# A change to a kernel

A Trainium2 kernel in raw Bass. Each change is traced through the code before it is run; then its result is given, and at the end why.

## The inputs

From the reference program:

~~~python
kernel_name = 'mk_flamingo_gated_d2_seqx_r4_47b527'
~~~

The reference program's inputs, by name, type and shape:

~~~text
x: float32 [16, 128, 512]
ctx_2048: float32 [16, 128, 512]
mask_BxS2_bk0: bool [16, 128]
g_xattn: float32 [2]
g_ffn: float32 [2]
L0_xattn_norm_w: float32 [512]
L0_xattn_wq: float32 [512, 512]
L0_xattn_wk: float32 [512, 512]
L0_xattn_wv: float32 [512, 512]
L0_xattn_wo: float32 [512, 512]
L0_xattn_wg: float32 [512, 512]
L0_ffn_weight: float32 [512, 512]
L0_ffn_bias: float32 [512]
L1_ffn_gate_w: float32 [16, 512]
L1_ffn_expert_bias: float32 [16]
L1_ffn_w1: float32 [16, 512, 352]
L1_ffn_w2: float32 [16, 352, 512]
L1_ffn_w3: float32 [16, 512, 352]
L1_ffn_sw1: float32 [512, 704]
L1_ffn_sw2: float32 [704, 512]
L1_ffn_sw3: float32 [512, 704]
~~~

## The kernel

This version passes the check below. Parts that the changes do not touch are left out, as marked.

~~~python
from contextlib import ExitStack
import concourse.bass as bass
from concourse import mybir
ALU = mybir.AluOpType
ACT = mybir.ActivationFunctionType
AX = mybir.AxisListType
F32 = mybir.dt.float32
F32R = mybir.dt.float32r
BF16 = mybir.dt.bfloat16
U8 = mybir.dt.uint8
U32 = mybir.dt.uint32
I32 = mybir.dt.int32
P = 128
NB, S, D = 16, 128, 512
KC = D // P
GB = 4
NG = NB // GB
GT = GB * S
NH, HD = 16, 32
HQ = P // HD
SCALE0 = float(HD) ** -0.5
SCALE1 = float(S) ** -0.5
MASKED = -1.0e30
ROUND = 1.5 * 2.0 ** 23
E, I, TOPK = 16, 352, 4
# ... lines 26 to 30 left out
UT = 4
IC = [P, P, I - 2 * P]
class Count:
    def __init__(self, sem, per, credit=False, before=0):
        self.sem, self.per, self.base = sem, per, before + (per if credit else 0)
    def grant(self, eng):
        eng.sem_inc(self.sem, self.per)
    def wait(self, eng, trip, k, own=None):
        eng.wait_ge(self.sem, trip * self.per + (self.base + k))
        if own is not None:
            eng.sem_inc(own, 1)
def mm3(pe, out, lhs, rhs, first, last):
    pe.matmul(out, lhs(0), rhs(0), start=first, stop=False)
    pe.matmul(out, lhs(0), rhs(1), start=False, stop=False)
    return pe.matmul(out, lhs(1), rhs(0), start=False, stop=last)
def program(nc, x, ctx_in, mask, g_x, g_f, norm_w, wq, wk, wv, wo, wg, fw, fb,
            gate_w, ebias, w1, w2, w3, sw1, sw2, sw3, out):
    with ExitStack() as top:
        def sb(name, shape, dt=F32):
            return top.enter_context(nc.sbuf_tensor(name, shape, dt))
        X = sb("X", [P, NB, D])
        bst = sb("bst", [P, NB, 6])
        mean = sb("mean", [P, NB])
        rstd = sb("rstd", [P, NB])
        tmp16 = sb("tmp16", [P, 11, NB])
        identF = sb("identF", [P, P])
        identB = sb("identB", [P, P], BF16)
# ... lines 58 to 60 left out
        tg = sb("tg", [P, 4])
# ... lines 62 to 70 left out
def start_up(nc, c, x, g_x, g_f):
    with ExitStack() as st:
        def sem(name):
            return st.enter_context(nc.semaphore(name))
# ... lines 75 to 112 left out
def row_scale(pool, c, done, eps, ms_eps=None):
    t = c["tmp16"]
    bst = c["bst"]
    var = t[:, 10, :]
    n = 0
    def step(instr):
        nonlocal n
        n += 1
        instr.then_inc(done, 1)
        pool.wait_ge(done, n)
    step(pool.tensor_tensor(t[:, 6, :], bst[:, :, 1], bst[:, :, 4], ALU.add))
    step(pool.tensor_scalar(c["mean"][:, :], t[:, 6, :], 0.5, None, ALU.mult))
# ... lines 125 to 132 left out
        step(pool.tensor_tensor(c["rstd"][:, :], t[:, 0, :], c["nhalf"][:, :], ALU.pow))
# ... lines 134 to 139 left out
    step(pool.tensor_tensor(c["rstd"][:, :], t[:, 1, :], t[:, 5, :], ALU.mult))
    return n
def attention_heads(nc, c, ctx_in, mask, norm_w, wq, wk, wv, wo, wg):
    X, identF = c["X"], c["identF"]
    with ExitStack() as st:
        def sb(name, shape, dt=F32):
            return st.enter_context(nc.sbuf_tensor(name, shape, dt))
        def sem(name):
            return st.enter_context(nc.semaphore(name))
        def bank(name, n):
            return [st.enter_context(nc.psum_tensor(f"{name}{i}", [P, 512], F32)) for i in range(n)]
# ... lines 151 to 157 left out
        xn = sb("xn", [P, 2, D])
# ... lines 159 to 170 left out
        upd = sb("upd", [P, 2, D])
# ... lines 172 to 174 left out
        T, M, SC, O = bank("T", 2), bank("M", 2), bank("SC", 2), bank("O", 2)
# ... lines 176 to 183 left out
        with nc.Block() as block:
# ... lines 185 to 195 left out
                pool.tensor_scalar(hg[:, :], c["tg"][:, 0:1], 0.5, None, ALU.mult).then_inc(hg_ready, 1)
# ... lines 197 to 215 left out
            def _(act):
                act.wait_ge(nw_in, 16)
                act.wait_ge(hg_ready, 1)
                for n, (dst, _, normed) in enumerate(names):
                    for kc in range(KC):
                        f = KC * n + kc
                        act.wait_ge(w_tr, f + 1)
                        act.activation(dst[:, 0, kc, :], T[f % 2][:, :], ACT.Copy,
                                       scale=scale_of(normed, kc)).then_inc(w_hi, 1)
# ... lines 225 to 243 left out
        NQ = GB * HQ
# ... lines 245 to 266 left out
        T_KINDS, M_KINDS = ("xT", "cT", "pT", "oT"), ("q", "k", "v", "g", "oP")
        SPLIT, BY_ACT, BY_DVE = ("xT", "cT", "oT"), ("q", "k", "g"), ("v", "oP")
        def of(kinds, steps=None):
            return [s for s in (plan if steps is None else steps) if s[0] in kinds]
# ... lines 271 to 286 left out
        c_in = [sem(f"c_in{q}") for q in range(2)]
# ... lines 288 to 290 left out
        t_fill = Count(sem("t_fill"), len(of(T_KINDS)), True, 4)
        t_hi = Count(sem("t_hi"), len(of(T_KINDS)), True, 4)
        t_lo = Count(sem("t_lo"), len(of(SPLIT)), True, 4)
        m_fill = Count(sem("m_fill"), len(of(M_KINDS)), True, 2 * KC)
        m_act = Count(sem("m_act"), len(of(BY_ACT)), True, 2 * KC)
        m_dve = Count(sem("m_dve"), len(of(BY_DVE)), True)
        s_fill = Count(sem("s_fill"), NQ)
# ... lines 298 to 303 left out
        added = Count(sem("added"), GB, True)
        HG = GB // 2
        GC = HG * S
        def tile_of(g, grp, j):
            return ((g + 1) * GB) % NB + j if grp == 2 else g * GB + grp * HG + j
        with nc.Block() as block:
            @block.sync
            def _(sp):
                def load(par, tile):
                    sp.dma_start(CT[:, par, :, :], ctx_in[bass.ds(tile, HG)].rearrange("b p d -> p b d"))\
                        .then_inc(c_in[par], 16)
# ... lines 315 to 323 left out
            def _(pool):
                added.grant(pool)
                def add(b):
# ... lines 327 to 334 left out
                def transposes(s, g, n):
                    kind = s[0]
                    bk = T[(n - 1) % 2]
                    if kind == "xT":
                        src = lambda k: xn[:, s[2] % 2, k * P:(k + 1) * P]
                    elif kind == "cT":
                        src = lambda k: CT[:, s[1] % 2, s[2], k * P:(k + 1) * P]
                    elif kind == "pT":
                        src = lambda k: pr[:, s[1] % 2, k, :]
                    else:
                        src = lambda k: o[:, s[1] % 2, k * P:(k + 1) * P]
                    for k in range(KC):
                        i = pe.transpose(bk[:, k * P:(k + 1) * P], src(k), identF[:, :])
                    i.then_inc(t_fill.sem, 1)
# ... lines 349 to 442 left out
            def _(act):
                t_hi.grant(act)
                m_act.grant(act)
                def evac(s, n):
                    kind, src = s[0], (T if s[0] in T_KINDS else M)[(n - 1) % 2][:, :]
                    if kind in ("xT", "cT"):
                        dst = (xT if kind == "xT" else cT)[:, s[1] % 2, 0, :, s[2] * S:(s[2] + 1) * S]
                        act.activation(dst, src.rearrange("p (k t) -> p k t", k=KC), ACT.Copy).then_inc(t_hi.sem, 1)
                    elif kind == "pT":
                        act.activation(pT[:, s[1] % 2, :, :].rearrange("p j m -> p (j m)"), src, ACT.Copy).then_inc(t_hi.sem, 1)
                    elif kind == "oT":
                        act.activation(oT[:, 0, :, :].rearrange("p k t -> p (k t)"), src, ACT.Copy).then_inc(t_hi.sem, 1)
                    elif kind == "g":
                        act.activation(gs[:, s[1] % 2, :], src, ACT.Tanh, scale=0.5).then_inc(m_act.sem, 1)
# ... lines 457 to 460 left out
                for s in prologue:
                    if s[0] in T_KINDS:
                        tf += 1
                        t_fill.wait(act, 0, tf - 4)
                        evac(s, tf)
                    else:
                        mf += 1
                        m_fill.wait(act, 0, mf - 2 * KC)
                        evac(s, mf)
                with act.Fori(0, NG) as g:
                    tf = mf = 0
                    for s in plan:
                        kind = s[0]
                        if kind in T_KINDS:
                            tf += 1
                            t_fill.wait(act, g, tf)
                            if kind in ("xT", "cT"):
                                if s[1] == 1:
                                    m_fill.wait(act, g, at(M_KINDS, ("g", -1)))
                                else:
                                    m_fill.wait(act, g, at(M_KINDS, ("g", HG - 1)))
                            elif kind == "pT":
                                pv.wait(act, g, s[1] - 1)
                            else:
                                m_fill.wait(act, g, at(M_KINDS, ("oP", s[1] - 1)))
                            evac(s, tf)
                        elif kind in M_KINDS:
# ... lines 488 to 490 left out
                            m_fill.wait(act, g, mf)
# ... lines 492 to 496 left out
                        elif kind == "S":
# ... lines 498 to 500 left out
                            act.activation(pp, pp, ACT.Exp, scale=SCALE0).then_inc(p_exp.sem, 1)
            @block.vector
            def _(dve):
                for s_ in (t_lo, m_dve, s_out, o_norm):
                    s_.grant(dve)
                def norm(tile, j):
                    dve.tensor_scalar(xn[:, j % 2, :], X[:, tile, :], c["mean"][:, bass.ds(tile, 1)],
                                      c["rstd"][:, bass.ds(tile, 1)], ALU.subtract, ALU.mult).then_inc(x_norm.sem, 1)
                def lo(s, n):
# ... lines 510 to 516 left out
                    dve.tensor_tensor(lo_, src, hi_.bitcast(F32), ALU.subtract).then_inc(t_lo.sem, 1)
                def mask_row(tile, b):
                    dve.tensor_scalar(mrow[:, b:b + 1, :], mask_all[:, bass.ds(tile, 1), :],
                                      -1.0, -MASKED, ALU.add, ALU.mult).then_inc(mrow_ready.sem, 1)
# ... lines 521 to 531 left out
                with dve.Fori(0, NG) as g:
                    tf = mf = 0
                    def stats(b):
                        added.wait(dve, g, b + 1, c["passed_dve"])
                        dve.bn_stats(c["bst"][:, g * GB + b, :], X[:, g * GB + b, :])
                    for s in plan:
                        kind = s[0]
                        if kind == "xT":
                            j = s[2]
                            t_fill.wait(dve, g, at(T_KINDS, ("xT", 1, j)) if s[1] == 2 else 0)
# ... lines 542 to 547 left out
                        elif kind in M_KINDS:
# ... lines 549 to 552 left out
                            m_fill.wait(dve, g, mf)
                            if kind == "v":
                                pv.wait(dve, g, (b - 1) * HQ)
                                dve.tensor_scalar(va[:, b % 2, :, 0:HD],
                                                  M[(mf - 1) % 2][:, :].rearrange("p (h d) -> p h d", h=NH),
                                                  mcol[:, bass.ds(g * GB + b, 1)], None, ALU.mult).then_inc(m_dve.sem, 1)
                            else:
                                m_act.wait(dve, g, at(BY_ACT, ("g", b)))
                                added.wait(dve, g, b - 1)
                                dve.scalar_tensor_tensor(out=upd[:, b % 2, :], in0=gs[:, b % 2, :], scalar=1.0,
                                                         in1=M[(mf - 1) % 2][:, :], op0=ALU.add, op1=ALU.mult)\
# ... lines 564 to 566 left out
                        elif kind == "S":
                            n = s[1]
                            s_fill.wait(dve, g, n + 1)
                            sc = SC[n % 2][:, :].rearrange("p (j m) -> p j m", j=HQ)
                            dve.tensor_reduce(mx[:, n % 2, :], sc, AX.X, ALU.max).then_inc(s_max.sem, 1)
                            s_max.wait(dve, g, n + 1)
                            t_fill.wait(dve, g, at(T_KINDS, ("pT", n - 2)))
                            dve.tensor_tensor(pr[:, n % 2, :, :], sc, mx[:, n % 2, :].unsqueeze(2).to_broadcast([P, HQ, S]),
                                              ALU.subtract).then_inc(s_out.sem, 1)
                            if n % HQ == HQ - 1:
                                mask_row(tile_of(g, 2, n // HQ), n // HQ)
                        elif kind == "on":
                            n = s[1]
                            b, half = n // 2, n % 2
                            pv.wait(dve, g, 2 * n + 2)
                            ov = O[half][:, 0:2 * HQ * (HD + 1)].rearrange("p (r j d) -> p r j d", r=2, j=HQ)
                            dve.reciprocal(rs[:, half, :, :], ov[:, :, :, HD]).then_inc(o_rec.sem, 1)
                            o_rec.wait(dve, g, n + 1)
                            if half == 0:
                                t_fill.wait(dve, g, at(T_KINDS, ("oT", b - 2)))
                            oo = o[:, b % 2, :].rearrange("p (j r d) -> p r j d", j=KC, r=HQ)
                            dve.tensor_tensor(oo[:, 2 * half:2 * half + 2, :, :], ov[:, :, :, 0:HD],
                                              rs[:, half, :, :].unsqueeze(3).to_broadcast([P, 2, HQ, HD]),
                                              ALU.mult).then_inc(o_norm.sem, 1)
                    stats(GB - 1)
def ternary_ffn(nc, c, fw, fb):
    X = c["X"]
    PAIR = 2
    with ExitStack() as st:
        def sb(name, shape, dt=F32):
# ... lines 597 to 604 stand in the diff
        wt = sb("fwt", [P, KC, D], BF16)
        wT = sb("fwT", [P, KC, D], BF16)
        dg = sb("fdg", [P, KC, P])
# ... lines 608 to 621 stand in the diff
            @block.sync
            def _(sp):
                sp.dma_start(raw[:, :, :], fw.rearrange("(o p) k -> p o k", p=P)).then_inc(w_in, 16)
                sp.dma_start(bias1[:, :], fb.rearrange("(a n) -> a n", a=1)).then_inc(b_in, 16)
            @block.gpsimd
            def _(pool):
                row_scale(pool, c, scales, 1e-5, 1e-8)
            @block.vector
            def _(dve):
                n = 0
                def step(instr):
                    nonlocal n
                    n += 1
                    instr.then_inc(prep, 1)
                    dve.wait_ge(prep, n)
                dve.wait_ge(w_in, 16)
                step(dve.tensor_reduce(sm[:, 0, :], raw[:, :, :], AX.X, ALU.add, apply_absolute_value=True))
                step(dve.tensor_scalar(sm[:, 1, :], sm[:, 0, :], 1.0 / D, None, ALU.mult))
                step(dve.tensor_scalar(sm[:, 2, :], sm[:, 1, :], 1e-8, None, ALU.add))
                step(dve.reciprocal(sm[:, 3, :], sm[:, 2, :]))
                for o in range(KC):
                    step(dve.tensor_scalar(wr[:, o, :], raw[:, o, :], sm[:, 3, o:o + 1], ROUND, ALU.mult, ALU.add))
                step(dve.tensor_scalar(wr[:, :, :], wr[:, :, :], -ROUND, 1.0, ALU.add, ALU.min))
                for o in range(KC):
                    step(dve.tensor_scalar(dg[:, o, :], c["identF"][:, :], sm[:, 1, o:o + 1], None, ALU.mult))
# ... lines 647 to 653 stand in the diff
            @block.tensor
            def _(pe):
                pe.wait_ge(prep, 4 + KC + 1 + KC + 1)
                for k in range(KC):
# ... lines 658 to 747 stand in the diff
        def sem(name):
# ... lines 749 to 872 stand in the diff
        nonlocal n
        n += 1
        instr.then_inc(done, 1)
        dve.wait_ge(done, n)
    T16 = [P, NB, E]
    s, sb_, big, eq, tri = r["s"], r["sb"], r["big"], r["eq"], r["tri"]
    step(dve.tensor_tensor(sb_[:, :, :], s[:, :, :], r["bias"][:, :].unsqueeze(1).to_broadcast(T16), ALU.add))
    def ranks(v, m, out):
        full = [P, NB, m, m]
        mine, other = v.unsqueeze(3).to_broadcast(full), v.unsqueeze(2).to_broadcast(full)
        a, b = (x_[:, 0:NB * m * m].rearrange("p (t i j) -> p t i j", t=NB, i=m) for x_ in (big, eq))
        step(dve.tensor_tensor(a, other, mine, ALU.is_gt))
        step(dve.tensor_tensor(b, other, mine, ALU.is_equal))
        step(dve.tensor_tensor(b, b, tri[:, 0:m, 0:m].unsqueeze(1).to_broadcast(full), ALU.mult))
        step(dve.tensor_tensor(a, a, b, ALU.add))
        step(dve.tensor_reduce(out, a, AX.X, ALU.add))
    gm, gr, gs = r["g"][:, 0, :, :], r["g"][:, 1, :, :], r["g"][:, 2, :, :]
    step(dve.tensor_reduce(gm, sb_[:, :, :].rearrange("p t (g e) -> p t g e", g=EG), AX.X, ALU.max))
    ranks(gm, EG, gr)
    step(dve.tensor_scalar(gr, gr, float(TOPG), None, ALU.is_lt))
    step(dve.tensor_scalar(gs, gr, -1.0, -MASKED, ALU.add, ALU.mult))
    in_groups = sb_[:, :, :].rearrange("p t (g e) -> p t g e", g=EG)
    wide = [P, NB, EG, E // EG]
    step(dve.tensor_tensor(in_groups, in_groups, gr.unsqueeze(3).to_broadcast(wide), ALU.mult))
    step(dve.tensor_tensor(in_groups, in_groups, gs.unsqueeze(3).to_broadcast(wide), ALU.add))
    ranks(sb_[:, :, :], E, r["rank"][:, :, :])
    step(dve.tensor_scalar(r["sel"][:, :, :], r["rank"][:, :, :], float(TOPK), None, ALU.is_lt))
    step(dve.tensor_tensor(sb_[:, :, :], s[:, :, :], r["sel"][:, :, :], ALU.mult))
    step(dve.tensor_reduce(r["sum"][:, 0, :], sb_[:, :, :], AX.X, ALU.add))
    step(dve.reciprocal(r["sum"][:, 1, :], r["sum"][:, 0, :]))
    step(dve.tensor_scalar(r["sum"][:, 1, :], r["sum"][:, 1, :], c["tg"][:, 3:4], None, ALU.mult))
    return step
def experts(nc, c, gate_w, ebias, w1, w2, w3, sw1, sw2, sw3, out):
# ... lines 906 to 908 left out
    with ExitStack() as st:
        def sb(name, shape, dt=F32):
            return st.enter_context(nc.sbuf_tensor(name, shape, dt))
# ... lines 912 to 914 left out
        with ExitStack() as st2:
            XT = st2.enter_context(nc.sbuf_tensor("XT", [P, 2, KC, NB * S], F32R))
# ... lines 917 to 919 left out
def routing(nc, c, m, XT, gate_w, ebias):
    X = c["X"]
    with ExitStack() as st2:
        def sem(name):
            return st2.enter_context(nc.semaphore(name))
        def sb2(name, shape, dt=F32):
            return st2.enter_context(nc.sbuf_tensor(name, shape, dt))
        NX = 4
        xn = sb2("exn", [P, NX, D])
# ... lines 929 to 944 left out
        T = [st2.enter_context(nc.psum_tensor(f"eT{i}", [P, 512], F32)) for i in range(2)]
# ... lines 946 to 949 left out
        (g_in, scales, tri_ok, gt, g_hi, g_lo, bias_ps, normed, t_fill, t_hi, t_lo, logits, sig, routed, iotas, counted,
         sel_ok, pads_in) = (
            sem(f"e_{n}") for n in ("g_in", "scales", "tri", "gt", "g_hi", "g_lo", "bias_ps", "normed", "t_fill",
                                    "t_hi", "t_lo", "logits", "sig", "routed", "iotas", "counted", "sel_ok", "pads_in"))
        row_out = [sem(f"e_row_out{b}") for b in range(NX)]
        with nc.Block() as block:
            @block.gpsimd
            def _(pool):
                row_scale(pool, c, scales, 1e-5)
                n = 0
                def step(instr):
                    nonlocal n
                    n += 1
                    instr.then_inc(iotas, 1)
                    pool.wait_ge(iotas, n)
# ... lines 965 to 981 left out
            def _(sp):
                sp.dma_start(gw[:, :], gate_w).then_inc(g_in, 16)
                sp.dma_start(b1[:, :], ebias.rearrange("(a n) -> a n", a=1)).then_inc(g_in, 16)
                for t in range(NB):
                    sp.wait_ge(normed, t + 1)
                    sp.dma_start(m["rows_d"][t * P:(t + 1) * P, :], xn[:, t % NX, :]).then_inc(row_out[t % NX], 16)
# ... lines 988 to 996 left out
            def _(pe):
# ... lines 998 to 1012 left out
                for t in range(NB):
                    pe.wait_ge(normed, t + 1)
# ... lines 1015 to 1019 left out
                    i.then_inc(t_fill, 1)
# ... lines 1021 to 1028 left out
            def _(act):
                act.wait_ge(gt, 1)
                act.activation(gwT[:, 0, :, :], G[:, 0:KC * E].rearrange("p (k e) -> p k e", k=KC), ACT.Copy).then_inc(g_hi, 1)
# ... lines 1032 to 1044 left out
                dve.tensor_copy(r["bias"][:, :], L[:, 0:E]).then_inc(routed, 1)
# ... lines 1046 to 1050 left out
                    dve.tensor_scalar(xn[:, t % NX, :], X[:, t, :], c["mean"][:, t:t + 1], c["rstd"][:, t:t + 1],
                                      ALU.subtract, ALU.mult).then_inc(normed, 1)
# ... lines 1053 to 1059 left out
                step(dve.tensor_tensor(r["sb"][:, :, :], r["sb"][:, :, :], r["sum"][:, 1, :].unsqueeze(2).to_broadcast(T16),
                                       ALU.mult))
# ... lines 1062 to 1095 left out
                step(dve.tensor_tensor(hit, hit, r["sb"][:, :, :].unsqueeze(2).to_broadcast(full), ALU.mult))
# ... lines 1097 to 1119 left out
def shared_expert(nc, c, m, XT, sw1, sw2, sw3):
    X = c["X"]
    with ExitStack() as st:
        def sb(name, shape, dt=F32):
            return st.enter_context(nc.sbuf_tensor(name, shape, dt))
        def sem(name):
            return st.enter_context(nc.semaphore(name))
        def bank(name, n):
            return [st.enter_context(nc.psum_tensor(f"{name}{i}", [P, 512], F32)) for i in range(n)]
# ... lines 1129 to 1135 left out
        A, B, Y = bank("eA", 2), bank("eB", 2), bank("eY", 2)
# ... lines 1137 to 1141 left out
        def wait(eng, s, n):
            if n > 0:
                eng.wait_ge(s, n)
        with nc.Block() as block:
# ... lines 1146 to 1179 left out
            def _(pe):
                def hidden(q):
# ... lines 1182 to 1187 left out
                    for W_, bk in ((W1[b], A[q % 2]), (W3[b], B[q % 2])):
                        for k in range(KC):
                            x_ = mm3(pe, bk[0:IC[ch], :], lambda j: W_[:, j, k, cols],
                                     lambda j: XT[:, j, k, gr * GT:(gr + 1) * GT], k == 0, k == KC - 1)
                    x_.then_inc(ab_fill, 1)
                def outer(u):
                    b = u // NG
                    pe.wait_ge(h_lo, 3 * u + 3)
                    for t in range(GB):
                        n = u * GB + t
                        wait(pe, y_out, n - 1)
                        for ch in range(3):
                            x_ = mm3(pe, Y[n % 2][:, :], lambda j: hT[0:IC[ch], j, ch, t * P:(t + 1) * P],
# ... lines 1201 to 1236 left out
                        dve.scalar_tensor_tensor(out=X[:, tt, :], in0=Y[n % 2][:, :], scalar=c["tg"][:, 3:4],
                                                 in1=X[:, tt, :], op0=ALU.mult, op1=ALU.add).then_inc(y_out, 1)
def expert_tiles(nc, c, m, w1, w2, w3, out):
    identF = c["identF"]
    J = NT + 3
    with ExitStack() as st:
        def sb(name, shape, dt=F32):
            return st.enter_context(nc.sbuf_tensor(name, shape, dt))
        def sem(name):
            return st.enter_context(nc.semaphore(name))
        def bank(name, n):
            return [st.enter_context(nc.psum_tensor(f"{name}{i}", [P, 512], F32)) for i in range(n)]
# ... lines 1249 to 1263 left out
        TX, TH = bank("t_TX", 1)[0], bank("t_TH", 1)[0]
# ... lines 1265 to 1272 left out
        with nc.Block() as block:
# ... lines 1274 to 1350 left out
            def _(pe):
# ... lines 1352 to 1354 left out
                def tx(turn, b):
                    pe.wait_ge(g_in[b % UT], 16 * turn)
                    for k in range(KC):
                        x_ = pe.transpose(TX[:, k * P:(k + 1) * P], xg[:, b % UT, k * P:(k + 1) * P], identF[:, :])
                    x_.then_inc(tx_fill, 1)
                def y(b):
                    for ch in range(3):
                        x_ = mm3(pe, Y[(b - 1) % 2][:, :], lambda j: hT[0:IC[ch], j, ch, :],
# ... lines 1363 to 1366 left out
                with pe.Fori(0, NT // UT) as i:
                    for b in range(UT):
                        n = i * UT + b
                        pe.wait_ge(tx_lo, n + 1)
                        for k in range(KC):
                            pe.wait_ge(w13_lo, 4 * n + k + 1)
                            for jx, jw in ((0, 0), (0, 1), (1, 0)):
                                for bk, j in ((H1, 0), (H3, 1)):
                                    x_ = pe.matmul(bk[b % 2][:, 0:I], xT[:, b % 2, jx, k, :], W13[:, jw, k, j, :],
# ... lines 1376 to 1384 left out
                        for ch in range(3):
                            x_ = pe.transpose(TH[0:IC[ch], ch * P:(ch + 1) * P], h[:, ch * P:ch * P + IC[ch]], identF[:, :])
# ... lines 1387 to 1392 left out
            def _(act):
# ... lines 1394 to 1398 left out
                def y_out(b):
                    act.activation(ys[:, (b - 1) % UT, :], Y[(b - 1) % 2][:, :], ACT.Copy,
                                   scale=wcol[:, (b - 1) % UT:(b - 1) % UT + 1]).then_inc(y_evac, 1)
# ... lines 1402 to 1510 left out
~~~

## The check

Each version is built for the chip and then run in the instruction-level simulator with its race detector on. The run must end, and the outputs must be finite and agree with the reference within bounds. A version can fail by a data race, a semaphore race, a deadlock, NaN or inf, wrong values, a read of memory that it has not written, or a refusal by the build. The simulator fills memory that was never written with NaN and refuses most reads of bytes that still belong to an earlier tile. The race detector takes semaphore waits and drains, with what follows from them, as order. Queue order serves between TensorE's matmuls and transposes, except in the row-tile case below; on another engine it does not order a compute instruction's write after an earlier compute instruction's read, whatever the distance. It also counts as data races, when nothing orders them, two engines on one PSUM bank and 32-partition quadrant, reads included; two matmuls from different row tiles of one tiling mode into one bank and quadrant; and two Pool instructions in which different Q7 cores both read or both write the same 16 partitions, the cores being counted from each operand's start partition. A wait on an engine's compute instruction covers its earlier compute instructions. Most reads of SBUF or PSUM bytes last written under another tensor's name are refused, padding included.

## Change 1, to the kernel above

~~~diff
--- before.py
+++ after.py
@@ -597,8 +597,8 @@
             return st.enter_context(nc.sbuf_tensor(name, shape, dt))
         def sem(name):
             return st.enter_context(nc.semaphore(name))
-        def bank(name, n, dt=F32):
-            return [st.enter_context(nc.psum_tensor(f"{name}{i}", [P, 2048 // mybir.dt.size(dt)], dt)) for i in range(n)]
+        def bank(name, n):
+            return [st.enter_context(nc.psum_tensor(f"{name}{i}", [P, 512], F32)) for i in range(n)]
         raw = sb("fraw", [P, KC, D])
         sm = sb("fsm", [P, 4, KC])
         wr = sb("fwr", [P, KC, D])
@@ -608,14 +608,14 @@
         bias1 = sb("fbias", [1, D])
         grow = sb("fgrow", [P, D])
         brow = sb("fbrow", [P, D])
-        u = sb("fu", [P, PAIR, D])
-        ur = sb("fur", [P, PAIR, D])
-        uq = sb("fuq", [P, PAIR, D], BF16)
-        uT = sb("fuT", [P, PAIR, D], BF16)
-        sc = sb("fsc", [P, PAIR, 4])
-        upd = sb("fupd", [P, PAIR, D])
-        TB = bank("fTB", 2, BF16)
-        M = bank("fM", 2)
+        u = sb("fu", [P, 2, PAIR, D])
+        ur = sb("fur", [P, 2, PAIR, D])
+        uT = sb("fuT", [P, 2, PAIR, D], BF16)
+        sc = sb("fsc", [P, 2, 4, PAIR])
+        upd = sb("fupd", [P, 2, PAIR, D])
+        TB = bank("fTB", 4)
+        M = bank("fM", 4)
+        u_done = sem("f_u_done")
         w_in, b_in, prep, w_tr, w_out, rows, rows_out, scales = (sem(f"f_{n}") for n in (
             "w_in", "b_in", "prep", "w_tr", "w_out", "rows", "rows_out", "scales"))
         with nc.Block() as block:
@@ -647,7 +647,7 @@
                 step(dve.tensor_scalar(wt[:, :, :], wr[:, :, :], -1.0, None, ALU.max))
                 for k in range(KC):
                     dve.wait_ge(w_tr, k + 1)
-                    dve.tensor_copy(wT[:, k, :], TB[k % 2][:, 0:D]).then_inc(w_out, 1)
+                    dve.tensor_copy(wT[:, k, :], TB[k % 2][:, :].bitcast(BF16)[:, 0:D]).then_inc(w_out, 1)
                 for i, (dst, s) in enumerate(((grow, 2), (brow, 2))):
                     dve.wait_ge(rows, i + 1)
                     dve.tensor_scalar(dst[:, :], M[i][:, :], c["tg"][:, s:s + 1], None, ALU.mult).then_inc(rows_out, 1)
@@ -658,90 +658,120 @@
                     if k >= 2:
                         pe.wait_ge(w_out, k - 1)
                     for o in range(KC):
-                        i = pe.transpose(TB[k % 2][:, o * P:(o + 1) * P], wt[:, o, k * P:(k + 1) * P], c["identB"][:, :])
+                        i = pe.transpose(TB[k % 2][:, :].bitcast(BF16)[:, o * P:(o + 1) * P],
+                                         wt[:, o, k * P:(k + 1) * P], c["identB"][:, :])
                     i.then_inc(w_tr, 1)
                 for o in range(KC):
                     i = pe.matmul(M[0][:, o * P:(o + 1) * P], c["onesF"][:, :], dg[:, o, :], start=True, stop=True)
                 i.then_inc(rows, 1)
                 pe.wait_ge(b_in, 16)
                 pe.matmul(M[1][:, :], c["onesF"][0:1, :], bias1[:, :], start=True, stop=True).then_inc(rows, 1)
-        q_step = Count(sem("q_step"), 7 * PAIR)
-        q_done = Count(sem("q_done"), PAIR)
-        t_fill = Count(sem("ft_fill"), PAIR)
-        t_out = Count(sem("ft_out"), PAIR, True)
-        m_fill = Count(sem("fm_fill"), PAIR)
-        m_out = Count(sem("fm_out"), PAIR, True)
-        added = Count(sem("fadded"), 2 * PAIR, True)
+        q_sc = Count(sem("q_sc"), 2)
+        q_small = Count(sem("q_small"), 3 * 2)
+        q_done = Count(sem("q_done"), 2 * PAIR, True)
+        t_fill = Count(sem("ft_fill"), 2 * PAIR, True)
+        t_out = Count(sem("ft_out"), 2 * PAIR, True)
+        m_fill = Count(sem("fm_fill"), 2 * PAIR, True)
+        m_out = Count(sem("fm_out"), 2 * PAIR, True)
+        biased = Count(sem("f_biased"), 2 * PAIR)
+        added = Count(sem("f_added"), 2 * PAIR, True)
+        def of(g, p, b):
+            return ((g + 1) * GB) % NB + b if p == 2 else (g * GB + NB - PAIR) % NB + b if p < 0 else g * GB + PAIR * p + b
         with nc.Block() as block:
             @block.vector
             def _(dve):
                 m_out.grant(dve)
-                with dve.Fori(0, NB // PAIR) as i:
-                    n = 0
-                    def step(instr):
-                        nonlocal n
-                        n += 1
-                        instr.then_inc(q_step.sem, 1)
-                        q_step.wait(dve, i, n)
+                q_done.grant(dve)
+                def quantise(g, p):
+                    par, k = p % 2, PAIR * p
                     for b in range(PAIR):
-                        t = i * PAIR + b
-                        t_fill.wait(dve, i, b + 1 - PAIR) if False else None
-                        t_out.wait(dve, i, b + 1 - PAIR)
-                        step(dve.tensor_scalar(u[:, b, :], X[:, t, :], c["mean"][:, bass.ds(t, 1)], c["rstd"][:, bass.ds(t, 1)],
-                                               ALU.subtract, ALU.mult))
-                        step(dve.tensor_reduce(sc[:, b, 0:1], u[:, b, :], AX.X, ALU.max, apply_absolute_value=True))
-                        m_out.wait(dve, i, b + 1 - PAIR)
-                        step(dve.tensor_scalar(sc[:, b, 1:2], sc[:, b, 0:1], 1.0 / 127.0, None, ALU.mult))
-                        step(dve.tensor_scalar(sc[:, b, 2:3], sc[:, b, 1:2], 1e-8, None, ALU.add))
-                        step(dve.reciprocal(sc[:, b, 3:4], sc[:, b, 2:3]))
-                        step(dve.tensor_scalar(ur[:, b, :], u[:, b, :], sc[:, b, 3:4], ROUND, ALU.mult, ALU.add))
-                        step(dve.tensor_scalar(uq[:, b, :], ur[:, b, :], -ROUND, None, ALU.add))
+                        t = of(g, p, b)
+                        dve.tensor_scalar(u[:, par, b, :], X[:, t, :], c["mean"][:, bass.ds(t, 1)], c["rstd"][:, bass.ds(t, 1)],
+                                          ALU.subtract, ALU.mult).then_inc(u_done, 1)
+                    dve.wait_ge(u_done, PAIR * (2 * g + p + 1))
+                    dve.tensor_reduce(sc[:, par, 0, :], u[:, par, :, :], AX.X, ALU.max, apply_absolute_value=True)\
+                        .then_inc(q_sc.sem, 1)
+                    q_sc.wait(dve, g, p + 1)
+                    for n, f in enumerate((lambda o, i: dve.tensor_scalar(o, i, 1.0 / 127.0, None, ALU.mult),
+                                           lambda o, i: dve.tensor_scalar(o, i, 1e-8, None, ALU.add), dve.reciprocal)):
+                        f(sc[:, par, n + 1, :], sc[:, par, n, :]).then_inc(q_small.sem, 1)
+                        q_small.wait(dve, g, 3 * p + n + 1)
                     for b in range(PAIR):
-                        m_fill.wait(dve, i, b + 1)
-                        added.wait(dve, i, 2 * (b + 1 - PAIR))
-                        dve.scalar_tensor_tensor(out=upd[:, b, :], in0=M[b][:, :], scalar=sc[:, b, 1:2], in1=grow[:, :],
-                                                 op0=ALU.mult, op1=ALU.mult).then_inc(m_out.sem, 1)
-                    for b in range(PAIR):
-                        t = i * PAIR + b
-                        added.wait(dve, i, 2 * (b + 1), c["passed_dve"])
-                        dve.bn_stats(c["bst"][:, t, :], X[:, t, :])
+                        t_fill.wait(dve, g, k + b + 1 - 2 * PAIR)
+                        dve.tensor_scalar(ur[:, par, b, :], u[:, par, b, :], sc[:, par, 3, b:b + 1], ROUND, ALU.mult, ALU.add)\
+                            .then_inc(q_done.sem, 1)
+                quantise(0, 0)
+                with dve.Fori(0, NG) as g:
+                    for p in range(2):
+                        quantise(g, p + 1)
+                        for b in range(PAIR):
+                            m_fill.wait(dve, g, PAIR * p + b + 1)
+                            added.wait(dve, g, PAIR * (p - 2) + b + 1)
+                            dve.scalar_tensor_tensor(out=upd[:, p, b, :], in0=M[PAIR * p + b][:, :], scalar=sc[:, p, 1, b:b + 1],
+                                                     in1=grow[:, :], op0=ALU.mult, op1=ALU.mult).then_inc(m_out.sem, 1)
+                        for b in range(PAIR):
+                            t = of(g, p - 1, b)
+                            added.wait(dve, g, PAIR * (p - 1) + b + 1, c["passed_dve"])
+                            dve.bn_stats(c["bst"][:, t, :], X[:, t, :])
+                for b in range(PAIR):
+                    t = NB - PAIR + b
+                    added.wait(dve, NG - 1, PAIR + b + 1)
+                    dve.bn_stats(c["bst"][:, t, :], X[:, t, :])
             @block.gpsimd
             def _(pool):
                 added.grant(pool)
-                with pool.Fori(0, NB // PAIR) as i:
-                    for b in range(PAIR):
-                        t = i * PAIR + b
-                        q_step.wait(pool, i, 7 * b + 1, c["passed_pool"])
-                        pool.tensor_tensor(X[:, t, :], X[:, t, :], brow[:, :], ALU.add).then_inc(added.sem, 1)
-                        m_out.wait(pool, i, b + 1, c["passed_pool"])
-                        added.wait(pool, i, 2 * b + 1, c["passed_pool"])
-                        pool.tensor_tensor(X[:, t, :], X[:, t, :], upd[:, b, :], ALU.add).then_inc(added.sem, 1)
+                with pool.Fori(0, NG) as g:
+                    for p in range(2):
+                        for b in range(PAIR):
+                            t, k = of(g, p, b), PAIR * p + b + 1
+                            q_done.wait(pool, g, k, c["passed_pool"])
+                            pool.tensor_tensor(X[:, t, :], X[:, t, :], brow[:, :], ALU.add).then_inc(biased.sem, 1)
+                        for b in range(PAIR):
+                            t, k = of(g, p, b), PAIR * p + b + 1
+                            m_out.wait(pool, g, k, c["passed_pool"])
+                            biased.wait(pool, g, k, c["passed_pool"])
+                            pool.tensor_tensor(X[:, t, :], X[:, t, :], upd[:, p, b, :], ALU.add).then_inc(added.sem, 1)
             @block.scalar
             def _(act):
                 t_out.grant(act)
-                with act.Fori(0, NB // PAIR) as i:
+                def uT_out(g, p):
                     for b in range(PAIR):
-                        t_fill.wait(act, i, b + 1)
-                        m_out.wait(act, i, b + 1 - PAIR)
-                        act.activation(uT[:, b, :], TB[b][:, 0:D], ACT.Copy).then_inc(t_out.sem, 1)
+                        k = PAIR * p + b + 1
+                        t_fill.wait(act, g, k)
+                        m_fill.wait(act, g, k - 2 * PAIR)
+                        act.activation(uT[:, p % 2, b, :], TB[(PAIR * p + b) % 4][:, :], ACT.Copy, bias=-ROUND)\
+                            .then_inc(t_out.sem, 1)
+                uT_out(0, 0)
+                with act.Fori(0, NG) as g:
+                    for p in range(2):
+                        uT_out(g, p + 1)
             @block.tensor
             def _(pe):
-                with pe.Fori(0, NB // PAIR) as i:
+                t_fill.grant(pe)
+                m_fill.grant(pe)
+                def transposes(g, p):
                     for b in range(PAIR):
-                        q_step.wait(pe, i, 7 * (b + 1))
-                        t_out.wait(pe, i, b + 1 - PAIR)
-                        for k in range(KC):
-                            x_ = pe.transpose(TB[b][:, k * P:(k + 1) * P], uq[:, b, k * P:(k + 1) * P], c["identB"][:, :])
+                        k = PAIR * p + b + 1
+                        q_done.wait(pe, g, k)
+                        t_out.wait(pe, g, k - 2 * PAIR)
+                        for j in range(KC):
+                            x_ = pe.transpose(TB[(PAIR * p + b) % 4][:, j * P:(j + 1) * P], ur[:, p % 2, b, j * P:(j + 1) * P],
+                                              c["identF"][:, :])
                         x_.then_inc(t_fill.sem, 1)
-                    for b in range(PAIR):
-                        t_out.wait(pe, i, b + 1)
-                        m_out.wait(pe, i, b + 1 - PAIR)
-                        for k in range(KC):
-                            x_ = pe.matmul(M[b][:, :], uT[:, b, k * P:(k + 1) * P], wT[:, k, :], start=k == 0, stop=k == KC - 1)
-                        x_.then_inc(m_fill.sem, 1)
+                transposes(0, 0)
+                with pe.Fori(0, NG) as g:
+                    for p in range(2):
+                        transposes(g, p + 1)
+                        for b in range(PAIR):
+                            k = PAIR * p + b + 1
+                            t_out.wait(pe, g, k)
+                            m_out.wait(pe, g, k - 2 * PAIR)
+                            for j in range(KC):
+                                x_ = pe.matmul(M[PAIR * p + b][:, :], uT[:, p, b, j * P:(j + 1) * P], wT[:, j, :],
+                                               start=j == 0, stop=j == KC - 1)
+                            x_.then_inc(m_fill.sem, 1)
 def attention_features(nc, c, ctx_in):
     X = c["X"]
-    PAIR = 2
     with ExitStack() as st:
         def sb(name, shape, dt=F32):
             return st.enter_context(nc.sbuf_tensor(name, shape, dt))
@@ -749,124 +779,162 @@
             return st.enter_context(nc.semaphore(name))
         def bank(name, n):
             return [st.enter_context(nc.psum_tensor(f"{name}{i}", [P, 512], F32)) for i in range(n)]
-        CX = sb("aCX", [P, PAIR, D])
-        xn = sb("axn", [P, PAIR, D])
-        q = sb("aq", [P, PAIR, 2, D], F32R)
-        k_ = sb("ak", [P, PAIR, 2, D], F32R)
-        vT = sb("avT", [P, PAIR, 2, D], F32R)
-        sg = sb("asg", [P, 2, D])
-        s = sb("as", [P, 2, 2, D], F32R)
-        T, SC, O = bank("aT", 2), bank("aSC", 2), bank("aO", 2)
+        CX = sb("aCX", [P, GB, D])
+        xn = sb("axn", [P, 2, D])
+        q = sb("aq", [P, 2, 2, D], F32R)
+        k_ = sb("ak", [P, 2, 2, D], F32R)
+        vT = sb("avT", [P, 2, 2, D], F32R)
+        sg = sb("asg", [P, KC, D])
+        s = sb("as", [P, KC, 2, D], F32R)
+        T, SC, O = bank("aT", 2), bank("aSC", KC), bank("aO", 2)
         scales = sem("a_scales")
         with nc.Block() as block:
             @block.gpsimd
             def _(pool):
                 row_scale(pool, c, scales, 1e-5)
-        c_in = [sem(f"ac_in{b}") for b in range(PAIR)]
-        normed = Count(sem("a_normed"), PAIR)
-        q_hi, k_hi, v_hi = (Count(sem(f"a_{n}"), PAIR) for n in ("q_hi", "k_hi", "v_hi"))
-        q_lo, k_lo, v_lo = (Count(sem(f"a_{n}"), PAIR, n != "k_lo") for n in ("q_lo", "k_lo", "v_lo"))
-        t_fill = Count(sem("at_fill"), PAIR)
-        NS = PAIR * KC
+        NS = GB * KC
+        c_in = [sem(f"ac_in{b}") for b in range(GB)]
+        normed, q_hi, k_hi, v_hi, q_lo, k_lo, t_fill = (
+            Count(sem(f"a_{n}"), GB) for n in ("normed", "q_hi", "k_hi", "v_hi", "q_lo", "k_lo", "t_fill"))
+        v_lo, x_new = Count(sem("a_v_lo"), GB, True), Count(sem("a_x_new"), GB, True)
         s_fill = Count(sem("as_fill"), NS)
-        s_sig = Count(sem("as_sig"), NS, True)
-        s_hi = Count(sem("as_hi"), NS)
+        s_hi = Count(sem("as_hi"), NS, True)
         s_lo = Count(sem("as_lo"), NS, True)
         s_used = Count(sem("as_used"), NS, True)
-        x_new = Count(sem("ax_new"), PAIR, True)
+        def tile_of(g, b):
+            return g * GB + b if b < GB else ((g + 1) * GB) % NB + b - GB
         with nc.Block() as block:
             @block.sync
             def _(sp):
-                with sp.Fori(0, NB // PAIR) as i:
-                    for b in range(PAIR):
-                        s_used.wait(sp, i, KC * (b + 1) - NS, c["passed_sp"])
-                        sp.dma_start(CX[:, b, :], ctx_in[bass.ds(i * PAIR + b, 1)].rearrange("b p d -> p (b d)"))\
-                            .then_inc(c_in[b], 16)
+                def load(tile, b):
+                    sp.dma_start(CX[:, b, :], ctx_in[bass.ds(tile, 1)].rearrange("b p d -> p (b d)")).then_inc(c_in[b], 16)
+                for b in range(GB):
+                    load(b, b)
+                with sp.Fori(0, NG) as g:
+                    for b in range(GB):
+                        t_fill.wait(sp, g, b + 1, c["passed_sp"])
+                        k_lo.wait(sp, g, b + 1, c["passed_sp"])
+                        load(tile_of(g, b + GB), b)
+                for b in range(GB):
+                    sp.wait_ge(c_in[b], 16 * (NG + 1))
             @block.vector
             def _(dve):
                 for s_ in (s_lo, x_new, v_lo):
                     s_.grant(dve)
-                with dve.Fori(0, NB // PAIR) as i:
-                    def norm(b):
-                        t = i * PAIR + b
-                        q_lo.wait(dve, i, b + 1 - PAIR)
-                        dve.tensor_scalar(xn[:, b, :], X[:, t, :], c["mean"][:, bass.ds(t, 1)], c["rstd"][:, bass.ds(t, 1)],
-                                          ALU.subtract, ALU.mult).then_inc(normed.sem, 1)
-                    norm(0)
-                    norm(1)
-                    for b in range(PAIR):
-                        t = i * PAIR + b
-                        v_hi.wait(dve, i, b + 1)
-                        dve.tensor_tensor(vT[:, b, 1, :], T[b][:, :], vT[:, b, 0, :].bitcast(F32), ALU.subtract)\
-                            .then_inc(v_lo.sem, 1)
-                        for n in range(KC):
-                            m = b * KC + n
-                            s_sig.wait(dve, i, m + 1)
-                            s_used.wait(dve, i, m - 1)
-                            dve.tensor_copy(s[:, m % 2, 0, :], sg[:, m % 2, :]).then_inc(s_hi.sem, 1)
-                            s_hi.wait(dve, i, m + 1)
-                            dve.tensor_tensor(s[:, m % 2, 1, :], sg[:, m % 2, :], s[:, m % 2, 0, :].bitcast(F32),
-                                              ALU.subtract).then_inc(s_lo.sem, 1)
-                        s_used.wait(dve, i, KC * (b + 1))
-                        dve.scalar_tensor_tensor(out=X[:, t, :], in0=O[b][:, :], scalar=c["tg"][:, 1:2], in1=X[:, t, :],
-                                                 op0=ALU.mult, op1=ALU.add).then_inc(x_new.sem, 1)
-                        x_new.wait(dve, i, b + 1, c["passed_dve"])
-                        dve.bn_stats(c["bst"][:, t, :], X[:, t, :])
+                def norm(g, b):
+                    t = tile_of(g, b)
+                    dve.tensor_scalar(xn[:, b % 2, :], X[:, t, :], c["mean"][:, bass.ds(t, 1)], c["rstd"][:, bass.ds(t, 1)],
+                                      ALU.subtract, ALU.mult).then_inc(normed.sem, 1)
+                def v_low(g, b):
+                    v_hi.wait(dve, g, b + 1)
+                    dve.tensor_tensor(vT[:, b % 2, 1, :], T[b % 2][:, :], vT[:, b % 2, 0, :].bitcast(F32), ALU.subtract)\
+                        .then_inc(v_lo.sem, 1)
+                def s_low(g, m):
+                    s_hi.wait(dve, g, m + 1)
+                    dve.tensor_tensor(s[:, m % KC, 1, :], sg[:, m % KC, :], s[:, m % KC, 0, :].bitcast(F32), ALU.subtract)\
+                        .then_inc(s_lo.sem, 1)
+                norm(0, 0)
+                norm(0, 1)
+                v_low(0, 0)
+                s_low(0, 0)
+                s_low(0, 1)
+                with dve.Fori(0, NG) as g:
+                    for m in range(NS):
+                        b, n = m // KC, m % KC
+                        s_low(g, m + 2)
+                        if n == 0:
+                            q_lo.wait(dve, g, b + 1)
+                            norm(g, b + 2)
+                        if n == 2:
+                            v_low(g, b + 1)
+                        if n == KC - 1:
+                            t = tile_of(g, b)
+                            s_used.wait(dve, g, m + 1)
+                            dve.scalar_tensor_tensor(out=X[:, t, :], in0=O[b % 2][:, :], scalar=c["tg"][:, 1:2], in1=X[:, t, :],
+                                                     op0=ALU.mult, op1=ALU.add).then_inc(x_new.sem, 1)
+                            x_new.wait(dve, g, b + 1, c["passed_dve"])
+                            dve.bn_stats(c["bst"][:, t, :], X[:, t, :])
             @block.gpsimd
             def _(pool):
-                q_lo.grant(pool)
-                with pool.Fori(0, NB // PAIR) as i:
-                    for b in range(PAIR):
-                        q_hi.wait(pool, i, b + 1, c["passed_pool"])
-                        pool.tensor_tensor(q[:, b, 1, :], xn[:, b, :], q[:, b, 0, :].bitcast(F32), ALU.subtract).then_inc(q_lo.sem, 1)
-                        k_hi.wait(pool, i, b + 1, c["passed_pool"])
-                        pool.tensor_tensor(k_[:, b, 1, :], CX[:, b, :], k_[:, b, 0, :].bitcast(F32), ALU.subtract).then_inc(k_lo.sem, 1)
+                def split(g, b):
+                    pool.tensor_copy(k_[:, b % 2, 0, :], CX[:, b % GB, :]).then_inc(k_hi.sem, 1)
+                    k_hi.wait(pool, g, b + 1, c["passed_pool"])
+                    pool.tensor_tensor(k_[:, b % 2, 1, :], CX[:, b % GB, :], k_[:, b % 2, 0, :].bitcast(F32), ALU.subtract)\
+                        .then_inc(k_lo.sem, 1)
+                    q_hi.wait(pool, g, b + 1, c["passed_pool"])
+                    pool.tensor_tensor(q[:, b % 2, 1, :], xn[:, b % 2, :], q[:, b % 2, 0, :].bitcast(F32), ALU.subtract)\
+                        .then_inc(q_lo.sem, 1)
+                for b in range(2):
+                    pool.wait_ge(c_in[b], 16)
+                    split(0, b)
+                with pool.Fori(0, NG) as g:
+                    for b in range(GB):
+                        s_fill.wait(pool, g, (b + 1) * KC, c["passed_pool"])
+                        pool.wait_ge(c_in[(b + 2) % GB], 16 * (g + 1) if b + 2 < GB else 16 * (g + 2))
+                        pool.sem_inc(c["passed_pool"], 1)
+                        split(g, b + 2)
             @block.scalar
             def _(act):
-                s_sig.grant(act)
-                with act.Fori(0, NB // PAIR) as i:
-                    for b in range(PAIR):
-                        s_used.wait(act, i, KC * (b + 1) - NS)
-                        normed.wait(act, i, b + 1)
-                        act.activation(q[:, b, 0, :], xn[:, b, :], ACT.Copy).then_inc(q_hi.sem, 1)
-                        act.wait_ge(c_in[b], 16 * i + 16)
-                        act.activation(k_[:, b, 0, :], CX[:, b, :], ACT.Copy).then_inc(k_hi.sem, 1)
-                        t_fill.wait(act, i, b + 1)
-                        act.activation(vT[:, b, 0, :], T[b][:, :], ACT.Copy).then_inc(v_hi.sem, 1)
+                s_hi.grant(act)
+                def sigmoids(g, m):
+                    s_fill.wait(act, g, m + 1)
+                    s_lo.wait(act, g, m + 1 - KC)
+                    act.activation(sg[:, m % KC, :], SC[m % KC][:, :], ACT.Sigmoid, scale=SCALE1)
+                    s_used.wait(act, g, m + 1 - KC)
+                    act.activation(s[:, m % KC, 0, :], SC[m % KC][:, :], ACT.Sigmoid, scale=SCALE1).then_inc(s_hi.sem, 1)
+                def q_high(g, b):
+                    normed.wait(act, g, b + 1)
+                    act.activation(q[:, b % 2, 0, :], xn[:, b % 2, :], ACT.Copy).then_inc(q_hi.sem, 1)
+                def v_high(g, b):
+                    t_fill.wait(act, g, b + 1)
+                    act.activation(vT[:, b % 2, 0, :], T[b % 2][:, :], ACT.Copy).then_inc(v_hi.sem, 1)
+                q_high(0, 0)
+                v_high(0, 0)
+                q_high(0, 1)
+                sigmoids(0, 0)
+                sigmoids(0, 1)
+                with act.Fori(0, NG) as g:
                     for m in range(NS):
-                        s_fill.wait(act, i, m + 1)
-                        s_lo.wait(act, i, m - 1)
-                        act.activation(sg[:, m % 2, :], SC[m % 2][:, :], ACT.Sigmoid, scale=SCALE1).then_inc(s_sig.sem, 1)
+                        b, n = m // KC, m % KC
+                        sigmoids(g, m + 2)
+                        if n == 2:
+                            s_used.wait(act, g, b * KC)
+                            v_high(g, b + 1)
+                        if n == 3:
+                            s_fill.wait(act, g, (b + 1) * KC)
+                            q_high(g, b + 2)
             @block.tensor
             def _(pe):
                 s_used.grant(pe)
-                with pe.Fori(0, NB // PAIR) as i:
-                    for b in range(PAIR):
-                        pe.wait_ge(c_in[b], 16 * i + 16)
-                        v_lo.wait(pe, i, b + 1 - PAIR)
-                        for k in range(KC):
-                            x_ = pe.transpose(T[b][:, k * P:(k + 1) * P], CX[:, b, k * P:(k + 1) * P], c["identF"][:, :])
-                        x_.then_inc(t_fill.sem, 1)
-                    def score(m):
-                        b, n = m // KC, m % KC
-                        if n == 0:
-                            q_lo.wait(pe, i, b + 1)
-                            k_lo.wait(pe, i, b + 1)
-                        s_sig.wait(pe, i, m - 1)
-                        mm3(pe, SC[m % 2][:, :], lambda h: q[:, b, h, n * P:(n + 1) * P], lambda h: k_[:, b, h, :],
-                            True, True).then_inc(s_fill.sem, 1)
-                    score(0)
-                    score(1)
+                def transposes(g, b):
+                    for k in range(KC):
+                        x_ = pe.transpose(T[b % 2][:, k * P:(k + 1) * P], CX[:, b % GB, k * P:(k + 1) * P], c["identF"][:, :])
+                    x_.then_inc(t_fill.sem, 1)
+                def score(g, m):
+                    b, n = m // KC, m % KC
+                    if n == 0:
+                        q_lo.wait(pe, g, b + 1)
+                    mm3(pe, SC[m % KC][:, :], lambda h: q[:, b % 2, h, n * P:(n + 1) * P], lambda h: k_[:, b % 2, h, :],
+                        True, True).then_inc(s_fill.sem, 1)
+                pe.wait_ge(c_in[0], 16)
+                transposes(0, 0)
+                for m in range(3):
+                    score(0, m)
+                with pe.Fori(0, NG) as g:
                     for m in range(NS):
                         b, n = m // KC, m % KC
-                        s_lo.wait(pe, i, m + 1)
+                        s_hi.wait(pe, g, m)
+                        score(g, m + 3)
+                        s_lo.wait(pe, g, m + 1)
                         if n == 0:
-                            v_lo.wait(pe, i, b + 1)
-                            x_new.wait(pe, i, b + 1 - PAIR)
-                        mm3(pe, O[b][:, :], lambda h: vT[:, b, h, n * P:(n + 1) * P], lambda h: s[:, m % 2, h, :],
+                            v_lo.wait(pe, g, b + 1)
+                            x_new.wait(pe, g, b - 1)
+                        mm3(pe, O[b % 2][:, :], lambda h: vT[:, b % 2, h, n * P:(n + 1) * P], lambda h: s[:, m % KC, h, :],
                             n == 0, n == KC - 1).then_inc(s_used.sem, 1)
-                        if m + 2 < NS:
-                            score(m + 2)
+                        if n == 1:
+                            pe.wait_ge(c_in[(b + 1) % GB], 16 * (g + 1) if b + 1 < GB else 16 * (g + 2))
+                            v_lo.wait(pe, g, b)
+                            transposes(g, b + 1)
 def route(dve, c, r, done, start):
     n = start
     def step(instr):
~~~

### Trace

1. The diff, in order.
 - `bank` in `ternary_ffn` loses its dtype, so every bank is F32 [P,512].
 - `u`, `ur`, `uT`, `sc`, `upd` gain a parity axis; `uq` goes; `TB` and `M` become 4 banks each; `u_done` is new.
 - The weight preparation views `TB` through `.bitcast(BF16)`.
 - The counters become 4 a trip, with credits on `q_done`, `t_fill`, `t_out`, `m_fill`, `m_out`, `added`; `of` is new.
 - DVE, ACT and PE of the FFN loop are pipelined one pair ahead; the transposes are fp32 and the ACT copy takes `bias=-ROUND`.
 - `attention_features` gets 4 `CX` slots, 4 `SC` banks, 4 slots of `sg` and `s`, Pool making `k_` hi, and ACT making `s` hi.

2. Space. FFN PSUM is 4 + 4 = 8 banks, and attention is T 2 + SC 4 + O 2 = 8, against 8 existing. FFN SBUF grows by about 12 KiB. The attention tensors are 8+4+8+8+8+8+16 = 60 KiB beside `X` at 32 KiB, far from 208 KiB.

3. Bitcast bank. [P,512] F32 viewed as BF16 is 1024 columns. Four transposes fill 0:512, each 128 columns, with unit step, even length and a 4-byte start. The Trainium skill's PSUM page says such a transpose puts each element at its own address. `wT` copies 0:D of the same view, so its bytes agree.

4. Are the quantised values still right? `ur` holds q + 12582912, exact in fp32. The transpose is fp32 in and fp32 out with `identF`. ACT then computes in·1 + (−ROUND) = q, at most 127 in size, exact in BF16. A constant bias on a Copy is within the affine that the ScalarE page describes.

5. DVE counts. `u_done` waits 2(2g+p+1). `quantise(0,0)` waits 2 after 2 increments; (0,1) waits 4; (3,2) waits 18 against 2+16 = 18. `q_sc` at (3,2) waits 6+3 = 9 against 1+8. `q_small` waits 18+9 = 27 against 3+24. All are met exactly.

6. Can DVE overwrite what DVE still reads? `u[par]` is rewritten two quantise calls later, and the call between waits on `u_done`, `q_sc` and `q_small`, issued after the old `ur` instruction. `sc[par,0]` is written after the `u_done` wait, whose instruction follows the earlier `upd` that read `sc[:, p, 1]`. Those reads are covered.

7. `ur` against PE: `t_fill.wait(g, k+b+1-4)`. For (0,0) it asks 1 and 2, met by the grant of 4. For (1,1), b=0, it asks 4+4−1 = 7, the third transpose set, which read `ur[1,0]`. For (3,2), b=1, it asks 16+2 = 18. The slots match.

8. PE and ACT. PE waits `q_done` at (3,2) for 12+4+6 = 22, against 4+2+16 = 22. `uT_out(3,2)` waits `t_fill` 22, against 4+18. Bank (2p+b)%4 is reused after `t_out` k−4. `uT[p%2,b]` is reused after `m_fill` k−4: at p=2 that is k=1,2, the p=0 matmuls, issued before transposes(g,2). M bank 2p+b waits for `m_out` k−4. No cycle appears, since each producer runs only one pair ahead.

9. X and statistics. Pool adds `brow` after `q_done` of that tile, whose `ur` follows the `u` read of X. The second add waits for `biased` 4g+k and `m_out`. `upd[p,b]` waits for `added` of the previous trip. At g=0, p=0, `of(0,-1,b)` = 14+b, with `added` asked 3 and 4, met by the grant: premature statistics of tiles 14 and 15. Are they kept? After the loop `added` is asked 19 and 20 of 20, and both are recomputed. The two writes are separated by many waits. Pool's later write to tiles 14 and 15 follows later `q_done` increments. At g=1 the index is 18%16 = 2, and g=3 gives 10; p=1 gives 4g+b. Every tile ends current.

10. Attention, CX. SP reloads slot b after `t_fill` b+1 and `k_lo` b+1, which cover PE's read and both Pool reads. `c_in` asks 16(g+1), or 16(g+2) for a wrapped slot: at g=3, b=3 PE asks 80 on slot 0, and five loads give 80. The next load on a slot is behind both users of the last, so no two DMAs share its semaphore in flight.

11. Score operands. The `k_lo` wait is gone from `score`. Does `q_lo` cover it? In `split`, `k_lo` precedes `q_lo` on Pool, and a wait on a compute instruction covers earlier compute instructions. Overwrites of `k_` and `q` lo wait for `s_fill` 4(b+1), and `q_high` waits for the same. Pool's own old read of `k_` hi is covered because those scores waited on `q_lo`. `xn` is rewritten after `q_lo` b+1. Pool's `tensor_copy` has SBUF operands only; the rounding to F32R is taken to match the DVE copy that the old code used for `s`.

12. SC banks. Score m+3 writes bank (m−1)%4 after `s_hi.wait(g, m)`, meaning that sigmoid m−1 is complete, both its reads included. The prologue fills 0, 1, 2. At g=3, m=15, ACT asks `s_fill` 48+18 = 66 against 67 scores.

13. `s` and `sg`. `sg` slot m%4 waits for `s_lo` m−3; `s` hi waits for `s_used` m−3. The lo half carries no `s_used` wait of its own: can DVE overwrite it early? `s_low(m)` waits on `s_hi` m+1, which ACT issues after `s_used` m−3, so the order passes through.

14. T, vT, O. `transposes(b+1)` waits `v_lo` b, tile b−1's last read of that T bank. `v_high(b+1)` waits `s_used` 4b, all output matmuls of tile b−1. `v_low` follows `v_hi`, so ACT and DVE never share the bank. O[b%2] waits `x_new` b−1, the prior user; at b=1 that is the previous trip's tile 3.

15. First-trip liveness. PE m=0 needs `s_lo` 1 and `v_lo` 1, both from the prologue. m=2 needs `s_lo` 3, from DVE m=0 after ACT's sigmoid 2, whose score was in the prologue. PE m=5 (score 8) needs `q_lo` 3 from Pool, needing `q_hi` 3 from ACT m=3, which needs `s_fill` 6 and `s_used` 2, already given. DVE m=3 waits `s_used` 4, whose `s_lo` 4 came at DVE m=1. It advances. The last trip asks `q_lo` 17 of 18, and `t_fill` 17 of 17.

16. X in attention: the update of tile t follows `s_used`, which descends from `normed`, so the earlier read is ordered. The extra norm of tiles 0 and 1 at g=3 is unused afterwards.

17. Weighing. No printed line leaves a hazard open. The riskiest new access is DVE's write of `s[:, m % KC, 1, :]` over PE's operand, closed by ACT's `s_used.wait(act, g, m + 1 - KC)` through `s_hi`. What remains is builder acceptance of the size-changing bitcast and the Pool F32R copy. The forecast is a pass.

Verdict before the run: it passes the check (chance of passing: 83 in 100).

### Result

The version passed the check.

## Why change 1 passed

A near version failed with a data race:

~~~text
RaceCondition: Single-core race (core 0)
WRITE(fu) without proper synchronization with prior op READ(fu) which is DVE instruction #395, but this WRITE is only synchronized with DVE instructions through #394.
Prior Instruction I-2672 : DVE TensorScalarPtr wait:S[ft_fill]>=1 out=[dt.float32@fur_set:[[2048, 128], [1, 512]]] in=[dt.float32@fu_set:[[1024, 128], [1, 512]], dt.float32@fsc_set+6:[[16, 128], [1, 1]], 12582912] op0=AluOpType.mult reverse0=False op1=AluOpType.add reverse1=False apply_transpose=False is_tensor_scalar_addr=False is_scalar_tensor_tensor=False is_tensor_tensor_scan=False negate_second_output=False  update:S[q_done]++1
[cut]
~~~

From that version to this one:

~~~diff
--- before.py
+++ after.py
@@ -609,5 +609,5 @@
         grow = sb("fgrow", [P, D])
         brow = sb("fbrow", [P, D])
-        u = sb("fu", [P, PAIR, D])
+        u = sb("fu", [P, 2, PAIR, D])
         ur = sb("fur", [P, 2, PAIR, D])
         uT = sb("fuT", [P, 2, PAIR, D], BF16)
@@ -687,8 +687,8 @@
                     for b in range(PAIR):
                         t = of(g, p, b)
-                        dve.tensor_scalar(u[:, b, :], X[:, t, :], c["mean"][:, bass.ds(t, 1)], c["rstd"][:, bass.ds(t, 1)],
+                        dve.tensor_scalar(u[:, par, b, :], X[:, t, :], c["mean"][:, bass.ds(t, 1)], c["rstd"][:, bass.ds(t, 1)],
                                           ALU.subtract, ALU.mult).then_inc(u_done, 1)
                     dve.wait_ge(u_done, PAIR * (2 * g + p + 1))
-                    dve.tensor_reduce(sc[:, par, 0, :], u[:, :, :], AX.X, ALU.max, apply_absolute_value=True)\
+                    dve.tensor_reduce(sc[:, par, 0, :], u[:, par, :, :], AX.X, ALU.max, apply_absolute_value=True)\
                         .then_inc(q_sc.sem, 1)
                     q_sc.wait(dve, g, p + 1)
@@ -699,5 +699,5 @@
                     for b in range(PAIR):
                         t_fill.wait(dve, g, k + b + 1 - 2 * PAIR)
-                        dve.tensor_scalar(ur[:, par, b, :], u[:, b, :], sc[:, par, 3, b:b + 1], ROUND, ALU.mult, ALU.add)\
+                        dve.tensor_scalar(ur[:, par, b, :], u[:, par, b, :], sc[:, par, 3, b:b + 1], ROUND, ALU.mult, ALU.add)\
                             .then_inc(q_done.sem, 1)
                 quantise(0, 0)
~~~

The easiest place to break is the reuse of `u` on DVE. `quantise` begins by writing `u`, before any wait of its own. `quantise(0, 0)` ends with `ur` instructions that read `u`, and between them and the next call's first write no wait names those reads or a later DVE instruction; the `t_fill` wait between the two reads is met by PE's grant.

`u[:, par, b, :]` with `par = p % 2` closes this. The next call writes the other half. The same half returns only two calls later, after the call between has run `dve.wait_ge(u_done, PAIR * (2 * g + p + 1))`. That wait names DVE instructions issued after the old `ur` reads, and so covers them.

The near version had one half. Its prior read writes `fur_set` at offset 0, takes its scale at `fsc_set+6` (par 0, row 3, b 0) and waits for `ft_fill` 1, which is 4 + (0 + 0 + 1 - 4). That is the b = 0 read of `quantise(0, 0)`, DVE #395. The write is likely the b = 0 one of `quantise(0, 1)`, synchronised only through #394.

The deciding rule is the check's: queue order on DVE does not order a write after an earlier read, and a wait on an engine's compute instruction covers its earlier compute instructions. The Trainium skill's VectorE page measures stale same-engine read-after-write. It gives no measurement of this write-after-read case, and its effect on a chip is not run.

The trace in hindsight. The forecast was right. Step 6 decided it: it asked whether DVE overwrites what DVE still reads, and closed `u[par]` with the intervening call's waits.

Step 16 is false in "is unused afterwards". At g = 3 the norm of tile 0 is read by `q_high(3, 4)` and Pool's `split(3, 4)`, whose `q` scores 16 to 18 read; that of tile 1 is read by `q_high(3, 5)` and `split(3, 5)`. None of these results reaches an output. Step 1 is also loose in "The counters become 4 a trip": `q_sc` counts 2 a trip and `q_small` 6, as step 5 uses them.

Step 17 named the `s` lo write as the riskiest access, though its closing line holds; the near run failed on `u`. Step 11 guessed that Pool's F32R copy rounds as DVE's did ("is taken to match"). The result settles the acceptance of that copy and of the bitcast, for the build and simulator only.

To carry over. When a raw Bass loop on VectorE is software-pipelined, check for each scratch buffer that a wait on its last read, or on something that completes only after that read or a later compute instruction of the same engine, or an explicit drain after that read, stands before the next write to the same half; if the call writes before it waits, two halves can supply that wait through the call between.
